# A change to a kernel

A Trainium2 kernel in raw Bass. Each change is traced through the code before it is run; then its result is given, and at the end why.

## The inputs

From the reference program:

~~~python
kernel_name = 'mk_seq_postln_d2_jaxref_r8_ea76f7'
~~~

The reference program's inputs, by name, type and shape:

~~~text
L0_attn_inputs: float32 [4, 512, 128]
L0_attn_ln_gamma: float32 [128]
L0_attn_ln_beta: float32 [128]
L0_attn_Wq: float32 [16, 16]
L0_attn_bq: float32 [16]
L0_attn_Wk: float32 [16, 16]
L0_attn_bk: float32 [16]
L0_attn_Wv: float32 [16, 16]
L0_attn_bv: float32 [16]
L0_attn_Wp: float32 [16, 16]
L0_attn_u_bias: float32 [8, 16]
L0_attn_v_bias: float32 [8, 16]
L0_attn_Wo: float32 [128, 128]
L0_attn_bo: float32 [128]
L0_ffn_rms_w: float32 [128]
L0_ffn_gate_w: float32 [8, 128]
L0_ffn_W1: float32 [8, 128, 512]
L0_ffn_b1: float32 [8, 512]
L0_ffn_W2: float32 [8, 512, 128]
L0_ffn_b2: float32 [8, 128]
L1_attn_W_in: float32 [128, 512]
L1_attn_b_in: float32 [512]
L1_attn_conv_w: float32 [256, 1, 3]
L1_attn_conv_b: float32 [256]
L1_attn_Wa: float32 [256, 256]
L1_attn_ba: float32 [256]
L1_attn_Wb: float32 [256, 256]
L1_attn_bb: float32 [256]
L1_attn_Wc: float32 [256, 256]
L1_attn_bc: float32 [256]
L1_attn_Wo: float32 [256, 128]
L1_attn_bo: float32 [128]
L1_attn_gamma: float32 [128]
L1_attn_beta: float32 [128]
L1_ffn_router_w: float32 [128, 14]
L1_ffn_w1: float32 [14, 128, 256]
L1_ffn_b1: float32 [14, 256]
L1_ffn_w2: float32 [14, 256, 128]
L1_ffn_b2: float32 [14, 128]
~~~

## The kernel

This version passes the check below. Parts that the changes do not touch are left out, as marked.

~~~python
from contextlib import ExitStack
import numpy as np
import concourse.bass as bass
from concourse import mybir
from concourse.alu_op_type import AluOpType as ALU
F32 = mybir.dt.float32
I32 = mybir.dt.int32
U32 = mybir.dt.uint32
ACT = mybir.ActivationFunctionType
AX = mybir.AxisListType
P = 128
B, S, D = 4, 512, 128
TB = S // P
NTOK = B * TB
H, DH = 8, 16
HG = 4
NG = H // HG
SCALE = float(D) ** -0.5
E0, F0 = 8, 512
E1, F1 = 14, 256
INNER = 256
NC = INNER // P
# ... lines 23 to 28 stand in the diff
NT0, NT1 = slot_tiles(E0), slot_tiles(E1)
WW0 = F0 + F0 + F0 // P + D
WW1 = F1 + F1 + F1 // P + D
def columns(fields):
    at, out = 0, {}
    for name, width in fields:
# ... lines 35 to 37 left out
FIELDS_A = [("ident", P), ("tri", P), ("wq", P), ("wk0", P), ("wk1", P), ("wv", 2 * D), ("m1_0", P), ("m2_0", P),
            ("m1_1", P), ("m2_1", P), ("wp", P), ("pem", H), ("gamma", 1), ("beta", 1), ("bq", 1), ("v", 1),
            ("pmask", 2), ("bk0", 1), ("bk1", 1), ("u0", 1), ("u1", 1), ("v0", 1), ("v1", 1), ("bv", 2 * D), ("bo", D),
# ... lines 41 to 51 stand in the diff
COL_B, WIDE_B = columns(FIELDS_E)
COL_R, WIDE_R = columns(FIELDS_R)
def plan_attention():
    jobs, plan = [], []
    def put(event):
        if event[0] == "job":
            jobs.append(event[1:])
            plan.append(("job", len(jobs) - 1))
        else:
            plan.append(event)
    per = NG * 2 * TB
# ... lines 63 to 69 stand in the diff
    for i in range(TB):
        put(("delta", 0, i))
    at(0, ("job", "v", 0))
# ... lines 73 to 75 left out
    for b in range(1, B):
        base = per * (b - 1)
        first = 3 if b == 1 else 0
# ... lines 79 to 92 left out
    for b in range(B):
        base = per * b
# ... lines 95 to 97 left out
        at(base + 22, ("job", "out", b), ("post", b))
        at(base + 23, ("post2", b))
        at(base + 25, ("rms", b))
# ... lines 101 to 108 stand in the diff
            plan.append(("values", s // TB - 1, s % TB))
            if (s // TB - 1) % 2 == 1 and s % TB == TB - 1:
                plan.append(("ctx", (s // TB - 1) // 2))
# ... lines 112 to 117 left out
        if s + 2 < STEPS:
            plan.append(("score", s + 2))
# ... lines 120 to 129 stand in the diff
    return plan
def plan_recurrence():
    head = {0: [("normed", 0)], 1: [("z", 0), ("in", 0), ("normed", 1)],
            2: [("conv", 0), ("normed", 2)], 3: [("normed", 3)]}
    plan = plan_after_experts(0, lambda b: head[b])
    for b in range(B + 1):
# ... lines 136 to 143 left out
        if b + 1 < B:
            plan += [("conv", b + 1)]
        if b >= 1:
            plan += [("x3", b - 1), ("router", b - 1)]
# ... lines 148 to 154 stand in the diff
    number = {j: k for k, j in enumerate(jobs)}
    power = {e: k + 1 for k, e in enumerate(e for e in plan if e[0] in ("stats", "post", "rms"))}
    variance = {e: k + 1 for k, e in enumerate(e for e in plan if e[0] in ("stats", "post"))}
    middle = plan_recurrence()
    final = plan_after_experts(1)
# ... lines 160 to 168 stand in the diff
        def sb(name, shape, dt=F32):
            return ctx.enter_context(nc.sbuf_tensor(name, shape, dt))
        def sem(name):
            return ctx.enter_context(nc.semaphore(name))
        banks = ctx.enter_context(nc.psum_tensor("banks", [P, 8, 512], F32))
        bank = [banks[:, i, :] for i in range(8)]
        ca = sb("ca", [P, WIDE_A])
        cb = sb("cb", [P, WIDE_B])
        def A(name, rows=slice(None)):
            at, w = COL_A[name]
            return ca[rows, at:at + w]
        def C(name, a=0, n=None, rows=slice(None)):
            at, w = COL_B[name]
            return cb[rows, at + a:at + a + (w - a if n is None else n)]
# ... lines 183 to 187 left out
        at = WIDE_T
# ... lines 189 to 203 left out
        wp0 = arena2[:, 0:E0 * WW0]
        att = arena2[:, E0 * WW0:E0 * WW0 + ATT2]
        arena3 = sb("arena3", [P, 2 * 2 * TB * S])
        probT = arena3[:, :].rearrange("p (r j t q) -> p r j t q", r=2, j=2, t=TB)
        cr2 = arena3[:, 0:WIDE_R]
        def R(name, a=0, n=None, rows=slice(None)):
# ... lines 210 to 217 stand in the diff
        beside = 2 * TB * H * HP
        delta = att[:, beside:beside + TB * HG * P].rearrange("p (i j c) -> p i j c", i=TB, j=HG)
# ... lines 220 to 224 left out
        t1 = sb("t1", [P, S])
        t2 = sb("t2", [P, S])
        t3 = sb("t3", [P, S])
# ... lines 228 to 230 left out
        yb = work[:, RING * F0:RING * (F0 + D)].rearrange("p (r d) -> p r d", r=RING)
# ... lines 232 to 236 left out
        wqT = t3[:, 0:P]
# ... lines 238 to 244 left out
        sta = sb("sta", [P, NTOK, 6])
        mva = sb("mva", [P, 2, NTOK, 2])
        rstda = sb("rstda", [P, 2, NTOK])
# ... lines 248 to 264 stand in the diff
            n = int(np.prod(dims))
            v = arena2[:, rec_at[0]:rec_at[0] + n]
# ... lines 267 to 279 left out
        s_ca = sem("s_ca")
        s_ct = sem("s_ct")
# ... lines 282 to 288 stand in the diff
        s_xbo = sem("s_xbo")
        s_set = sem("s_set")
        s_pow = sem("s_pow")
        s_gstep = sem("s_gstep")
        s_v = sem("s_v")
# ... lines 294 to 303 left out
        s_outd = sem("s_outd")
# ... lines 305 to 311 left out
        s_vset = sem("s_vset")
        s_cr = sem("s_cr")
# ... lines 314 to 322 stand in the diff
        s_ystore = [[sem(f"s_ystore{l}_{r}") for r in range(RING)] for l in range(2)]
        s_xT = [sem(f"s_xT{l}") for l in range(2)]
# ... lines 325 to 329 left out
        s_yb = [sem(f"s_yb{l}") for l in range(2)]
        s_z1 = sem("s_z1")
        s_turn = sem("s_turn")
        s_took = sem("s_took")
# ... lines 334 to 350 left out
        DA, PT, CTX, JOB = bank[4], bank[5], bank[6], bank[7]
# ... lines 352 to 364 left out
        def after(name, *where):
            return done[number[(name, *where)]]
        block = ctx.enter_context(nc.Block())
        @block.sync
        def _(eng):
            eng.dma_start(xa[:, 0:TB, :], x_view[:, 0:TB, :]).then_inc(s_x[0], 16)
            eng.dma_start(ca[:, :], ca_in[:, :]).then_inc(s_ca, 16)
# ... lines 372 to 409 stand in the diff
            eng.wait_ge(s_store, 16 * B)
        @block.gpsimd
        def _(eng):
            eng.memset(half[:, :], -0.5).then_inc(s_set, 1)
            eng.memset(zeros[:, :], 0.0).then_inc(s_set, 1)
            eng.memset(xnT[:, S:QW], 0.0).then_inc(s_set, 1)
# ... lines 416 to 421 left out
            def rsqrt(var, dst, width, scale, eps, need):
                eng.wait_ge(*need)
                if steps[0]:
                    eng.wait_ge(s_gstep, steps[0])
                eng.tensor_scalar(dst, var, scale, eps, ALU.mult, ALU.add).then_inc(s_gstep, 1)
# ... lines 427 to 435 stand in the diff
                    for g in range(NG):
                        eng.tensor_tensor(T(f"kb{g}"), T(f"kb{g}"), T(f"ka{g}"), ALU.subtract).then_inc(s_kd, 1)
                elif kind == "normz" and b:
                    eng.wait_ge(s_job, number[("zT", b - 1)] + 1)
                    eng.wait_ge(s_pow, power[("stats", b)])
# ... lines 441 to 477 left out
                    eng.tensor_tensor(delta[:, i, :, :], A("ident").unsqueeze(1).broadcast_to([P, HG, P]),
                                      corr[:, b % 2, i, g * HG:(g + 1) * HG].unsqueeze(2).broadcast_to([P, HG, P]),
                                      ALU.mult).then_inc(s_delta, 1)
                elif kind == "post":
                    rsqrt(mv[:, 1, :, 1], rstd[:, 1, :], TB, 1.0, 1e-5, (s_var, variance[e]))
                elif kind == "post2":
                    eng.wait_ge(s_pow, power[("post", b)])
                    for t in range(TB):
                        eng.tensor_scalar(xb[:, b * TB + t, :], xb[:, b * TB + t, :], mv[:, 1, t, 0:1],
                                          rstd[:, 1, t:t + 1], ALU.subtract, ALU.mult).then_inc(s_x1, 1)
# ... lines 488 to 514 stand in the diff
                    deviations(0, kind, b, 1)
                elif kind == "u":
                    for c in range(NC):
                        eng.wait_ge(s_uf, NC * b + c + 1)
                        eng.wait_ge(s_rsg, NC * b + c + 1)
                        eng.tensor_tensor(uu[:, r, c, :], uu[:, r, c, :], sg[:, r, c, :], ALU.mult).then_inc(s_u, 1)
                elif kind == "gate":
                    for c in range(NC):
                        eng.wait_ge(s_ract, 3 * (NC * b + c) + 2)
                        eng.tensor_tensor(gb[:, r, c, :], gb[:, r, c, :], uu[:, r, c, :], ALU.mult).then_inc(s_bu, 1)
                elif kind == "scan":
                    for c in range(NC):
                        eng.wait_ge(s_scan, NC * b + c + 1)
                        eng.wait_ge(s_ract, 3 * (NC * b + c) + 3)
# ... lines 529 to 539 stand in the diff
            for kind, *w in plan:
# ... lines 541 to 579 left out
                elif kind == "rms":
                    b = w[0]
                    for t in range(b * TB, b * TB + TB):
                        eng.wait_ge(s_x1, t + 1)
                        if t:
# ... lines 585 to 593 stand in the diff
                    eng.wait_ge(s_h[l], m + 1)
                    if not first:
# ... lines 596 to 600 left out
                    tile(m, m % RING, m < RING)
# ... lines 602 to 608 stand in the diff
                if kind == "in":
# ... lines 610 to 628 left out
                elif kind == "gate":
                    for c in range(NC):
                        for q, (dst, f, bias) in enumerate(((ga, ACT.Sigmoid, "ba"), (gb, ACT.Sigmoid, "bb"),
                                                            (gc, ACT.Tanh, "bc"))):
                            eng.wait_ge(s_rg, 3 * (NC * b + c) + q + 1)
                            if b >= 2:
# ... lines 635 to 638 left out
                                if q == 2:
# ... lines 640 to 652 stand in the diff
                    p, i = divmod(s, TB)
# ... lines 654 to 708 left out
                elif kind == "job":
# ... lines 710 to 770 left out
                    elif name == "out":
                        eng.wait_ge(*after("cxT", a[0]))
                        eng.wait_ge(s_wo, 1)
                        for t in range(TB):
                            mm = eng.matmul(bk[:, t * D:(t + 1) * D], cxT[:, t * P:(t + 1) * P], wo[:, :],
                                            start=True, stop=True)
                    elif name == "xT":
                        eng.wait_ge(s_xn2, TB * (a[0] + 1))
                        for t in range(TB):
                            mm = eng.transpose(bk[:, t * P:(t + 1) * P], xc[:, a[0] * TB + t, :], ident)
                    elif name == "logits":
                        eng.wait_ge(*after("xT", a[0]))
                        eng.wait_ge(s_cb, 16)
# ... lines 784 to 803 stand in the diff
                    if not first:
                        eng.wait_ge(s_act[l], (m - (RING - 1)) * CH)
                    for c in range(CH):
                        mm = eng.matmul(bank[r][:, c * P:(c + 1) * P], wbuf[:, r, c * P:(c + 1) * P], xTs[:, r, :],
                                        start=True, stop=True)
                    mm.then_inc(s_h[l], 1)
                def result(m, r, first):
# ... lines 811 to 813 left out
                    for c in range(CH):
                        mm = eng.matmul(bank[3 + r][:, 0:D], hT[:, r, c * P:(c + 1) * P],
# ... lines 816 to 823 left out
                with eng.Fori(2, nt // RING) as it:
                    for r in range(RING):
                        transpose(it * RING + r, r, it)
                        hidden(it * RING + (r - 1), (r - 1) % RING, False)
                        result(it * RING + (r - 2), (r - 2) % RING, False)
# ... lines 829 to 835 stand in the diff
                if (kind, b) in turn and turn[(kind, b)] > 1:
                    eng.wait_ge(s_took, turn[(kind, b)] - 1)
                if kind == "in":
                    eng.wait_ge(s_z1, TB * (b + 1))
                    for t in range(TB):
                        mm = eng.transpose(bank[6][:, t * P:(t + 1) * P], z[:, t, :], ident)
# ... lines 842 to 862 left out
                elif kind == "out":
# ... lines 864 to 866 left out
                    for t in range(TB):
                        eng.matmul(bank[7][:, t * P:(t + 1) * P], ident, R("bo1"), start=True, stop=False)
                        for k in range(NC):
                            mm = eng.matmul(bank[7][:, t * P:(t + 1) * P], ga[:, r, k, t * P:(t + 1) * P],
                                            R("wo1", k * D, D), start=False, stop=(k == NC - 1))
                    mm.then_inc(s_ro, 1)
                elif kind == "router":
                    eng.wait_ge(s_x3, TB * (b + 1))
                    for t in range(TB):
                        mm = eng.transpose(bank[6][:, t * P:(t + 1) * P], xb[:, b * TB + t, :], ident)
                    mm.then_inc(s_turn, 1)
                elif kind == "logits":
                    eng.wait_ge(s_took, turn[("router", b)])
                    for t in range(TB):
# ... lines 881 to 887 stand in the diff
            last = [None]
            tally = {}
            def count(s):
                tally[s.name] = tally.get(s.name, 0) + 1
                last[0] = (s, tally[s.name])
                return s
            def own():
                eng.wait_ge(*last[0])
# ... lines 896 to 903 left out
            eng.tensor_copy(sel.rearrange("p (j d) -> p j d", j=HG),
                            A("ident").rearrange("p (j d) -> p j d", j=HG)[:, :, 0:DH]).then_inc(count(s_v), 1)
            def stats(rows, half_, sem_out):
                own()
                for t in range(TB):
                    eng.bn_stats(st[:, t, :], rows(t)).then_inc(count(s_v), 1)
# ... lines 910 to 917 stand in the diff
                    stats(lambda t: xa[:, b * TB + t, :], 0, s_var)
# ... lines 919 to 964 left out
                elif kind == "job" and jobs[w[0]][0] not in by_act:
# ... lines 966 to 1024 left out
                    elif name == "out":
                        b = a[0]
                        eng.wait_ge(s_xbo, b + 1)
                        eng.tensor_tensor(xb[:, b * TB:(b + 1) * TB, :], bk.rearrange("p (t d) -> p t d", t=TB),
                                          xb[:, b * TB:(b + 1) * TB, :], ALU.add).then_inc(count(s_outd), 1)
                    elif name == "xT":
                        if a[0]:
                            eng.wait_ge(s_job, number[("logits", a[0] - 1)] + 1)
# ... lines 1033 to 1111 stand in the diff
                    if not first:
                        eng.wait_ge(s_y[l], m - (RING - 1))
                        eng.wait_ge(s_yb[l], m - (RING - 1))
                    eng.tensor_copy(wbuf[:, r, 0:width], wp[:, bass.ds(off, width)]).then_inc(s_wb[l], 1)
# ... lines 1116 to 1141 left out
            def stats_of(rows, k, tiles):
# ... lines 1143 to 1146 left out
                for t in tiles:
                    eng.bn_aggr(mva[:, k, t, :], sta[:, t, :]).then_inc(count(s_var if t == tiles[-1] else s_v), 1)
            def normed_of(dst, rows, k, tiles, sem_each):
                own()
                for t in tiles:
# ... lines 1152 to 1165 stand in the diff
                    own()
                    eng.memset(pj[:, r, c, 0:2], 0.0).then_inc(count(s_v), 1)
            for kind, b in middle:
# ... lines 1169 to 1227 left out
                elif kind == "router":
                    eng.wait_ge(s_turn, turn[(kind, b)])
                    if b:
                        eng.wait_ge(s_turn, turn[("logits", b - 1)])
                    own()
# ... lines 1233 to 1242 stand in the diff
                if kind == "sum":
                    returned(1, b, tiles)
                elif kind == "normed":
                    eng.wait_ge(s_pow, npow + place_of[(1, "sum", b)])
                    normed_of(lambda t: xc[:, t, :], xc, 0, tiles, s_fin)
def kernel(**inputs):
# ... lines 1249 to 1277 left out
    pem, pmask = np.zeros((P, H), f32), np.zeros((P, 2), f32)
# ... lines 1279 to 1320 left out
    for l, (E, nt) in enumerate(((E0, NT0), (E1, NT1))):
# ... lines 1322 to 1327 left out
    def experts(w1, b1, w2, b2):
        E, _, F = w1.shape
# ... lines 1330 to 1337 left out
    args = [nc.dram_tensor(n + "_in", v.shape, F32, kind="ExternalInput").ap() for n, v in arrays.items()]
    args.append(nc.dram_tensor("out", (B, S, D), F32, kind="ExternalOutput").ap())
# ... lines 1340 to 1342 left out
~~~

## The check

Each version is built for the chip and then run in the instruction-level simulator with its race detector on. The run must end, and the outputs must be finite and agree with the reference within bounds. A version can fail by a data race, a semaphore race, a deadlock, NaN or inf, wrong values, a read of memory that it has not written, or a refusal by the build. The simulator fills memory that was never written with NaN and refuses most reads of bytes that still belong to an earlier tile.

## Change 1, to the kernel above

~~~diff
--- before.py
+++ after.py
@@ -23,6 +23,8 @@
 RING = 3
 HP = 32
 STEPS = B * NG * 2 * TB
+DW = D + 1
+REGION = B * S
 def slot_tiles(experts):
     most = (B * S + experts * (P - 1)) // P
     return -(-most // RING) * RING
@@ -41,11 +43,11 @@
             ("wo0", D), ("wo1", D)]
 FIELDS_T = [("cos0", S), ("cos1", S), ("sin0", S), ("sin1", S), ("ka0", S), ("ka1", S), ("kb0", S), ("kb1", S)]
 FIELDS_E = [("upper", P), ("ones", P), ("rms", D), ("gate", E0),
-            ("rev0", NTOK * E0), ("run0", NTOK * E0), ("thr0", NTOK * E0), ("slot0", NT0 * E0)]
+            ("rev0", NTOK * E0), ("thr0", NTOK * E0), ("slot0", NT0 * E0)]
 FIELDS_R = [("bo1", D), ("gamma1", 1), ("beta1", 1), ("win", 2 * INNER), ("bin", 2 * NC), ("cw", NC * 3), ("cb", NC),
             ("wa", NC * INNER), ("wb", NC * INNER), ("wc", NC * INNER), ("ba", NC), ("bb", NC), ("bc", NC),
             ("wo1", NC * D), ("router", E1),
-            ("rev1", NTOK * E1), ("run1", NTOK * E1), ("thr1", NTOK * E1), ("slot1", NT1 * E1)]
+            ("rev1", NTOK * E1), ("thr1", NTOK * E1), ("slot1", NT1 * E1)]
 FIELDS_B = FIELDS_E + FIELDS_R
 COL_A, WIDE_A = columns(FIELDS_A)
 COL_T, WIDE_T = columns(FIELDS_T)
@@ -63,7 +65,7 @@
     later = {}
     def at(step, *events):
         later.setdefault(step, []).extend(events)
-    for e in (("stats", 0), ("normz", 0), ("kd", 0), ("job", "pem", 0), ("job", "wqT", 0), ("job", "fold", 0),
+    for e in (("stats", 0), ("normz", 0), ("ids", 0), ("kd", 0), ("job", "pem", 0), ("job", "wqT", 0), ("job", "fold", 0),
               ("job", "bias", 0), ("job", "zT", 0), ("job", "t1", 0, 0), ("job", "t2", 0, 0), ("job", "k", 0, 0),
               ("kb", 0, 0), ("q", 0, 0), ("job", "corr", 0)):
         put(e)
@@ -101,8 +103,10 @@
         at(base + 28, ("xn2", b))
         at(base + 30, ("job", "xT", b))
         at(base + 31, ("job", "logits", b))
+        at(base + 32, ("job", "rank", b))
+        at(base + 33, ("scatter", b))
     plan += [("score", 0), ("exp", 0, 0), ("exp", 0, 1), ("score", 1)]
-    for s in range(STEPS + 2 * per):
+    for s in range(STEPS + 2 * per + 2):
         if s < STEPS:
             plan.append(("turn", s, 0))
         if TB <= s < STEPS + TB:
@@ -120,10 +124,8 @@
     assert not later, later
     return jobs, plan
 def plan_after_experts(l, steps_of=lambda b: [("normed", b)]):
-    plan = [("gather", 0), ("gather", 1), ("sum", 0)]
+    plan = [("sum", 0)]
     for b in range(1, B + 1):
-        if b + 1 < B:
-            plan.append(("gather", b + 1))
         if b < B:
             plan.append(("sum", b))
         plan += steps_of(b - 1)
@@ -148,7 +150,7 @@
         if b < B:
             plan += [("scan", b)]
         if b >= 1:
-            plan += [("logits", b - 1)]
+            plan += [("logits", b - 1), ("rank", b - 1), ("scatter", b - 1)]
     return plan
 def build(nc, x_in, ca_in, ct_in, cb_in, wp0_in, wp1_in, out):
     jobs, plan = plan_attention()
@@ -160,9 +162,9 @@
     order = [(0, *e) for e in middle if e[0] in ("sum", "normed", "out")]
     order += [(1, *e) for e in final if e[0] == "sum"]
     place_of = {e: k + 1 for k, e in enumerate(order)}
-    turn = {e: k + 1 for k, e in enumerate(e for e in middle if e[0] in ("in", "router", "logits"))}
-    xs = [nc.dram_tensor(f"slots_in_{l}", (n * P, D), F32, kind="Internal").ap() for l, n in ((0, NT0), (1, NT1))]
-    ys = [nc.dram_tensor(f"slots_out_{l}", (n * P, D), F32, kind="Internal").ap() for l, n in ((0, NT0), (1, NT1))]
+    turn = {e: k + 1 for k, e in enumerate(e for e in middle if e[0] in ("in", "router", "logits", "rank"))}
+    xs = [nc.dram_tensor(f"regions_{l}", ((E + 1) * REGION, DW), F32, kind="Internal").ap() for l, E in ((0, E0), (1, E1))]
+    ys = [nc.dram_tensor(f"returned_{l}", (B * S + P, D), F32, kind="Internal").ap() for l in range(2)]
     x_view = x_in.rearrange("b (t p) d -> p (b t) d", p=P)
     out_view = out.rearrange("b (t p) d -> p (b t) d", p=P)
     with ExitStack() as ctx:
@@ -210,8 +212,9 @@
             at, w = COL_R[name]
             return cr2[rows, at + a:at + a + (w - a if n is None else n)]
         xa = sb("xa", [P, NTOK, D])
-        xb = sb("xb", [P, NTOK, D])
-        xc = sb("xc", [P, NTOK, D])
+        xbw = sb("xb", [P, NTOK, DW])
+        xcw = sb("xc", [P, NTOK, DW])
+        xb, xc = xbw[:, :, 0:D], xcw[:, :, 0:D]
         z = sb("z", [P, TB, D])
         xnT = sb("xnT", [P, QW])
         vv = att[:, 0:2 * TB * H * HP].rearrange("p (r t d) -> p r t d", r=2, t=TB)
@@ -248,17 +251,22 @@
         half = sb("half", [P, NTOK])
         junk = sb("junk", [P, D])
         xnT2 = sb("xnT2", [P, S])
-        slotcmp = t1[0:1, :]
         ssq = sb("ssq", [P, NTOK])
-        zeros = sb("zeros", [P, D])
+        zeros = sb("zeros", [P, DW])
         lg = sb("lg", [P, NTOK * E1])
-        rt = [arena3[:, WIDE_R + i * NTOK * E1:WIDE_R + (i + 1) * NTOK * E1] for i in range(5)]
-        assert WIDE_R + 5 * NTOK * E1 + RING * D <= 4 * TB * S
+        assert WIDE_R + RING * DW <= 4 * TB * S
+        pick = sb("pick", [P, TB * E1])
+        each = TB + 1
+        own_flat, upto_flat, run = (sb(n, [P, E1 * each]) for n in ("own", "upto_tile", "run"))
+        own_, upto_tile = (v[:, :].rearrange("p (e i) -> p e i", i=each) for v in (own_flat, upto_flat))
         sm = sb("sm", [P, 6, NTOK])
         pos = sb("pos", [P, NTOK], I32)
-        tex = sb("tex", [1, NT1])
+        rowsum = sb("rowsum", [P, 1])
+        tab = sb("tab", [1, 4, NT1])
         offs = sb("offs", [1, NT1], I32)
-        xt = arena3[:, 4 * TB * S - RING * D:4 * TB * S].rearrange("p (r d) -> p r d", r=RING)
+        rows_at = sb("rows_at", [1, NT1], I32)
+        back = sb("back", [P, RING], I32)
+        xt = arena3[:, 4 * TB * S - RING * DW:4 * TB * S].rearrange("p (r d) -> p r d", r=RING)
         xTs = t2[:, 0:RING * P].rearrange("p (r q) -> p r q", r=RING)
         rec_at = [0]
         def rec(*dims):
@@ -282,7 +290,12 @@
         s_cb = sem("s_cb")
         s_w0 = sem("s_w0")
         s_w1 = sem("s_w1")
-        s_zs = sem("s_zs")
+        s_zs = [sem(f"s_zs{l}") for l in range(2)]
+        s_ids = sem("s_ids")
+        s_pick = [sem(f"s_pick{l}") for l in range(2)]
+        s_pos = [sem(f"s_pos{l}") for l in range(2)]
+        s_tab = [sem(f"s_tab{l}") for l in range(2)]
+        s_back = [sem(f"s_back{l}") for l in range(2)]
         s_z = sem("s_z")
         s_x1 = sem("s_x1")
         s_xn2 = sem("s_xn2")
@@ -314,9 +327,7 @@
         s_wo = sem("s_wo")
         s_var = sem("s_var")
         s_sq = sem("s_sq")
-        s_rt = sem("s_rt")
         s_rte = sem("s_rte")
-        s_rtp = sem("s_rtp")
         s_disp = [sem(f"s_disp{l}") for l in range(2)]
         s_gath = [[sem(f"s_gath{l}_{b}") for b in range(B)] for l in range(2)]
         s_xload = [[sem(f"s_xload{l}_{r}") for r in range(RING)] for l in range(2)]
@@ -372,38 +383,40 @@
             eng.dma_start(ct, ct_in[:, :]).then_inc(s_ct, 16)
             eng.dma_start(xa[:, TB:, :], x_view[:, TB:, :]).then_inc(s_x[1], 16)
             eng.dma_start(cb[:, :], cb_in[:, 0:WIDE_B]).then_inc(s_cb, 16)
-            eng.dma_start(wp0, wp0_in[:, :]).then_inc(s_w0, 16)
-            eng.wait_ge(s_set, 3)
-            for l, nt in ((0, NT0), (1, NT1)):
-                for m in range(0, nt, 3):
-                    eng.dma_start(xs[l][m * P:(m + 3) * P, :].rearrange("(t p) d -> p t d", p=P),
-                                  zeros[:, :].unsqueeze(1).broadcast_to([P, 3, D])).then_inc(s_zs, 16)
-            def expert_rows(l, nt):
+            eng.wait_ge(s_ids, 1)
+            for l, E in ((0, E0), (1, E1)):
+                for k in range(E + 1):
+                    eng.dma_start(xs[l][k * REGION:(k + 1) * REGION, :].rearrange("(t p) d -> p t d", p=P),
+                                  zeros[:, :].unsqueeze(1).broadcast_to([P, NTOK, DW])).then_inc(s_zs[l], 16)
+                if l == 0:
+                    eng.dma_start(wp0, wp0_in[:, :]).then_inc(s_w0, 16)
+            def expert_rows(l, E, nt):
                 def load(m, r):
+                    at_row = eng.value_load(rows_at[0:1, bass.ds(m, 1)], min_val=0, max_val=(E + 1) * REGION - P)
+                    eng.dma_start(xt[:, r, :], xs[l][bass.ds(at_row, P), :]).then_inc(s_xload[l][r], 16)
+                def again(m, r):
                     eng.wait_ge(s_xT[l], m - RING + 1)
-                    eng.dma_start(xt[:, r, :], xs[l][bass.ds(m * P, P), :]).then_inc(s_xload[l][r], 16)
-                def store(m, r):
-                    eng.wait_ge(s_yb[l], m + 1)
-                    eng.dma_start(ys[l][bass.ds(m * P, P), :], yb[:, r, :]).then_inc(s_ystore[l][r], 16)
+                    eng.wait_ge(s_back[l], m - RING + 1)
+                    load(m, r)
                 eng.wait_ge(s_disp[l], 16 * NTOK)
+                eng.wait_ge(s_tab[l], 2)
+                for m in range(2 * RING):
+                    (again if m >= RING else load)(m, m % RING)
+                with eng.Fori(2, nt // RING) as it:
+                    for r in range(RING):
+                        again(it * RING + r, r)
                 for r in range(RING):
-                    eng.dma_start(xt[:, r, :], xs[l][r * P:(r + 1) * P, :]).then_inc(s_xload[l][r], 16)
-                for m in range(2 * RING):
-                    load(m + RING, m % RING)
-                    if m >= 2:
-                        store(m - 2, (m - 2) % RING)
-                with eng.Fori(2, nt // RING - 1) as it:
-                    for r in range(RING):
-                        load(it * RING + (r + RING), r)
-                        store(it * RING + (r - 2), (r - 2) % RING)
-                for m in range(nt - RING - 2, nt):
-                    store(m, m % RING)
+                    eng.wait_ge(s_ystore[l][r], 16 * (nt // RING))
+                for b in range(B):
+                    eng.dma_start(xa[:, b * TB:(b + 1) * TB, :],
+                                  ys[l][b * S:(b + 1) * S, :].rearrange("(t p) d -> p t d", p=P)).then_inc(s_gath[l][b], 16)
             eng.wait_ge(s_pv, NPAIR * TB)
             eng.dma_start(cr2, cb_in[:, WIDE_B:WIDE_B + WIDE_R]).then_inc(s_cr, 16)
-            eng.wait_ge(*after("logits", B - 1))
+            eng.wait_ge(*after("rank", B - 1))
             eng.dma_start(wp1, wp1_in[:, :]).then_inc(s_w1, 16)
-            expert_rows(0, NT0)
-            expert_rows(1, NT1)
+            eng.wait_ge(s_xbo, B)
+            expert_rows(0, E0, NT0)
+            expert_rows(1, E1, NT1)
             for b in range(B):
                 eng.wait_ge(s_fin, TB * (b + 1))
                 eng.dma_start(out_view[:, b * TB:(b + 1) * TB, :], xc[:, b * TB:(b + 1) * TB, :]).then_inc(s_store, 16)
@@ -427,9 +440,17 @@
                 steps[0] += 1
                 eng.wait_ge(s_gstep, steps[0])
                 eng.tensor_tensor(dst, dst, half[:, 0:width], ALU.pow).then_inc(s_pow, 1)
+            def scatter(l, b, rows_from):
+                eng.wait_ge(s_zs[l], 16 * ((E0, E1)[l] + 1))
+                eng.wait_ge(s_pos[l], b + 1)
+                for t in range(b * TB, (b + 1) * TB):
+                    eng.indirect_dma_start(xs[l][:, :], bass.IndirectOffsetOnAxis(ap=pos[:, t:t + 1], axis=0),
+                                           rows_from[:, t, :], None).then_inc(s_disp[l], 16)
             for e in plan:
                 kind, b = e[0], e[1]
-                if kind == "stats":
+                if kind == "scatter":
+                    scatter(0, b, xcw)
+                elif kind == "stats":
                     rsqrt(mv[:, 0, :, 1], rstd[:, 0, :], TB, 1.0, 1e-5, (s_var, variance[e]))
                 elif kind == "kd":
                     eng.wait_ge(s_ct, 16)
@@ -488,27 +509,35 @@
                 elif kind == "rms":
                     rsqrt(ssq[:, b * TB:(b + 1) * TB], rstd[:, 2, :], TB, 1.0 / D, 1e-6, (s_sq, TB * (b + 1)))
             nvar = len(variance)
-            def move(l, rows_from, ready):
-                eng.wait_ge(s_zs, 16 * ((NT0 + NT1) // 3))
-                eng.wait_ge(*ready)
-                for t in range(NTOK):
-                    eng.indirect_dma_start(xs[l][:, :], bass.IndirectOffsetOnAxis(ap=pos[:, t:t + 1], axis=0),
-                                           rows_from[:, t, :], None).then_inc(s_disp[l], 16)
-                for r in range(RING):
-                    eng.wait_ge(s_ystore[l][r], 16 * ((NT0, NT1)[l] // RING))
-            def gather(l, b):
-                for t in range(b * TB, (b + 1) * TB):
-                    eng.indirect_dma_start(xa[:, t, :], None, ys[l][:, :],
-                                           bass.IndirectOffsetOnAxis(ap=pos[:, t:t + 1], axis=0))\
-                       .then_inc(s_gath[l][b], 16)
+            def results(l, nt):
+                def tokens(m, r, turn):
+                    eng.wait_ge(s_xload[l][r], 16 * (turn + 1))
+                    if not isinstance(turn, int) or turn:
+                        eng.wait_ge(s_ystore[l][r], 16 * turn)
+                    eng.tensor_copy(back[:, r:r + 1], xt[:, r, D:DW].bitcast(I32)).then_inc(s_back[l], 1)
+                def store(m, r):
+                    eng.wait_ge(s_yb[l], m + 1)
+                    eng.wait_ge(s_back[l], m + 1)
+                    eng.indirect_dma_start(ys[l][:, :], bass.IndirectOffsetOnAxis(ap=back[:, r:r + 1], axis=0),
+                                           yb[:, r, :], None).then_inc(s_ystore[l][r], 16)
+                for m in range(2 * RING):
+                    tokens(m, m % RING, m // RING)
+                    if m >= 2:
+                        store(m - 2, (m - 2) % RING)
+                with eng.Fori(2, nt // RING) as it:
+                    for r in range(RING):
+                        tokens(it * RING + r, r, it)
+                        store(it * RING + (r - 2), (r - 2) % RING)
+                for m in (nt - 2, nt - 1):
+                    store(m, m % RING)
             def deviations(l, kind, b, k):
                 tiles = slice(b * TB, (b + 1) * TB)
                 rsqrt(mva[:, k, tiles, 1], rstda[:, k, tiles], TB, 1.0, 1e-5, (s_var, nvar + place_of[(l, kind, b)]))
-            move(0, xc, (s_rt, 4))
+            results(0, NT0)
             for kind, b in middle:
                 r = b % 2
-                if kind == "gather":
-                    gather(0, b)
+                if kind == "scatter":
+                    scatter(1, b, xbw)
                 elif kind in ("sum", "out"):
                     deviations(0, kind, b, 0)
                 elif kind == "normed":
@@ -529,11 +558,9 @@
                         eng.tensor_tensor(ga[:, r, c, :], ga[:, r, c, :], gc[:, r, c, :], ALU.mult).then_inc(s_cy, 1)
                         eng.wait_ge(s_cy, 2 * (NC * b + c) + 1)
                         eng.tensor_tensor(ga[:, r, c, :], ga[:, r, c, :], uu[:, r, c, :], ALU.add).then_inc(s_cy, 1)
-            move(1, xb, (s_rt, 8))
+            results(1, NT1)
             for kind, b in final:
-                if kind == "gather":
-                    gather(1, b)
-                elif kind == "sum":
+                if kind == "sum":
                     deviations(1, kind, b, 0)
         @block.scalar
         def _(eng):
@@ -585,9 +612,9 @@
                             eng.wait_ge(s_sq, t)
                         eng.activation(junk[:, :], xb[:, t, :], ACT.Square, accum_out=ssq[:, t:t + 1])\
                            .then_inc(s_sq, 1)
-            def router_exp(l, E, need):
-                eng.wait_ge(s_rt, need)
-                eng.activation(rt[1][:, 0:NTOK * E], rt[0][:, 0:NTOK * E], ACT.Exp).then_inc(s_rte, 1)
+            def router_exp(l, E):
+                eng.wait_ge(s_pick[l], B)
+                eng.activation(lg[:, 0:NTOK * E], lg[:, 0:NTOK * E], ACT.Exp).then_inc(s_rte, 1)
             def experts(l, nt, F, func):
                 CH = F // P
                 def tile(m, r, first):
@@ -602,7 +629,7 @@
                 with eng.Fori(2, nt // RING) as it:
                     for r in range(RING):
                         tile(it * RING + r, r, False)
-            router_exp(0, E0, 1)
+            router_exp(0, E0)
             experts(0, NT0, F0, ACT.Silu)
             for kind, b in middle:
                 r = b % 2
@@ -640,13 +667,23 @@
                                     eng.wait_ge(s_cy, 2 * (NC * (b - 2) + c) + 1)
                             eng.activation(dst[:, r, c, :], bank[4 + (3 * (NC * b + c) + q) % 2][:, :], f,
                                            bias=R(bias, c, 1)).then_inc(s_ract, 1)
-            router_exp(1, E1, 5)
+            router_exp(1, E1)
             experts(1, NT1, F1, ACT.Gelu)
         @block.tensor
         def _(eng):
             ident = A("ident")
             eng.wait_ge(s_ca, 16)
             used = {}
+            def ranks(l, b, into):
+                E = (E0, E1)[l]
+                into_te = into[:, 0:TB * E].rearrange("p (t e) -> p t e", t=TB)
+                eng.wait_ge(s_pick[l], b + 1)
+                eng.matmul(into_te, C("upper"), own_[:, 0:E, 1:TB + 1].rearrange("p e t -> p t e"), start=True, stop=False)
+                mm = eng.matmul(into_te, C("ones"), upto_tile[:, 0:E, 0:TB].rearrange("p e t -> p t e"),
+                                start=False, stop=True)
+                if b == B - 1:
+                    mm = eng.matmul(into[:, TB * E:(TB + 1) * E], C("ones"), upto_tile[:, 0:E, TB], start=True, stop=True)
+                return mm
             for kind, *w in plan:
                 if kind == "score":
                     s = w[0]
@@ -784,20 +821,16 @@
                         for t in range(TB):
                             mm = eng.matmul(bk[:, t * E0:(t + 1) * E0], xnT2[:, t * P:(t + 1) * P], C("gate"),
                                             start=True, stop=True)
+                    elif name == "rank":
+                        mm = ranks(0, a[0], bk)
                     mm.then_inc(s_job, 1)
-            def counts(l, E):
-                eng.wait_ge(s_rt, 4 * l + 2)
-                eng.matmul(bank[0][:, 0:NTOK * E], C("upper"), rt[2][:, 0:NTOK * E], start=True, stop=True)\
-                   .then_inc(s_rtp, 1)
-                eng.matmul(bank[1][:, 0:NTOK * E], C("ones"), rt[2][:, 0:NTOK * E], start=True, stop=True)\
-                   .then_inc(s_rtp, 1)
             def experts(l, nt, F):
                 CH = F // P
                 def transpose(m, r, it):
                     eng.wait_ge(s_xload[l][r], (it + 1) * 16)
                     if not (isinstance(m, int) and m == 0):
                         eng.wait_ge(s_xTs[l], m)
-                    eng.transpose(bank[6][:, 0:P], xt[:, r, :], ident).then_inc(s_xT[l], 1)
+                    eng.transpose(bank[6][:, 0:P], xt[:, r, 0:D], ident).then_inc(s_xT[l], 1)
                 def hidden(m, r, first):
                     eng.wait_ge(s_xTs[l], m + 1)
                     eng.wait_ge(s_wb[l], m + 1)
@@ -829,7 +862,6 @@
                 hidden(nt - 1, RING - 1, False)
                 result(nt - 2, RING - 2, False)
                 result(nt - 1, RING - 1, False)
-            counts(0, E0)
             experts(0, NT0, F0)
             for kind, b in middle:
                 r = b % 2
@@ -881,7 +913,9 @@
                         mm = eng.matmul(bank[6][:, t * E1:(t + 1) * E1], xnT2[:, t * P:(t + 1) * P], R("router"),
                                         start=True, stop=True)
                     mm.then_inc(s_turn, 1)
-            counts(1, E1)
+                elif kind == "rank":
+                    eng.wait_ge(s_took, turn[("logits", b)])
+                    ranks(1, b, bank[6]).then_inc(s_turn, 1)
             experts(1, NT1, F1)
         @block.vector
         def _(eng):
@@ -910,8 +944,107 @@
                 own()
                 for t in range(TB):
                     eng.bn_aggr(mv[:, half_, t, :], st[:, t, :]).then_inc(count(sem_out if t == TB - 1 else s_v), 1)
+            def by_tile(v, E):
+                return v.rearrange("p (t e) -> p t e", e=E)
+            def over_e(v, E):
+                return v.unsqueeze(2).broadcast_to([P, TB, E])
+            top, total, best, place = sm[:, 0, 0:TB], sm[:, 1, :], sm[:, 2, 0:TB], sm[:, 3, 0:TB]
+            def choose(l, b, logits, freed):
+                E = (E0, E1)[l]
+                N = TB * E
+                K = (C, R)[l]
+                mine = own_[:, 0:E, :]
+                part = lg[:, b * N:(b + 1) * N]
+                own()
+                if b == 0:
+                    eng.memset(mine[:, :, 0:1], 0.0).then_inc(count(s_v), 1)
+                eng.tensor_reduce(top, by_tile(logits, E), AX.X, ALU.max).then_inc(count(s_v), 1)
+                own()
+                eng.tensor_tensor(by_tile(part, E), by_tile(logits, E), over_e(top, E), ALU.subtract)\
+                   .then_inc(count(freed), 1)
+                own()
+                eng.scalar_tensor_tensor(out=pick[:, 0:N], in0=part, scalar=0.0, in1=K(f"rev{l}", 0, N),
+                                         op0=ALU.is_ge, op1=ALU.mult).then_inc(count(s_v), 1)
+                own()
+                eng.tensor_reduce(best, by_tile(pick[:, 0:N], E), AX.X, ALU.max).then_inc(count(s_v), 1)
+                own()
+                eng.tensor_tensor(mine[:, :, 1:TB + 1].rearrange("p e t -> p t e"), by_tile(pick[:, 0:N], E),
+                                  over_e(best, E), ALU.is_equal).then_inc(count(s_v), 1)
+                own()
+                eng.tensor_tensor_scan(upto_flat[:, 0:E * each], run[:, 0:E * each], own_flat[:, 0:E * each], 0.0,
+                                       ALU.mult, ALU.add).then_inc(count(s_pick[l]), 1)
+            def put_in_place(l, b, found, freed):
+                E = (E0, E1)[l]
+                N = TB * E
+                own()
+                eng.tensor_tensor(by_tile(pick[:, 0:N], E), by_tile(found[:, 0:N], E),
+                                  own_[:, 0:E, 1:TB + 1].rearrange("p e t -> p t e"), ALU.mult).then_inc(count(freed), 1)
+                own()
+                eng.tensor_reduce(place, by_tile(pick[:, 0:N], E), AX.X, ALU.add).then_inc(count(s_v), 1)
+                own()
+                eng.scalar_tensor_tensor(out=pos[:, b * TB:(b + 1) * TB], in0=best, scalar=float(REGION), in1=place,
+                                         op0=ALU.mult, op1=ALU.add).then_inc(count(s_pos[l]), 1)
+                if b < B - 1:
+                    eng.tensor_copy(own_[:, 0:E, 0:1], upto_tile[:, 0:E, TB:TB + 1]).then_inc(count(s_v), 1)
+            def tabulate(l, totals, nt, width):
+                E = (E0, E1)[l]
+                K = (C, R)[l]
+                first = slice(0, 1)
+                ntile, upto = sm[0:1, 4, 0:E], sm[0:1, 5, 0:E]
+                tex, before, rest, region = (tab[:, i, 0:nt] for i in range(4))
+                over = t1[0:1, 0:E * NTOK].rearrange("p (e i) -> p e i", e=E)
+                slots = t1[0:1, 0:nt * E].rearrange("p (m e) -> p m e", e=E)
+                held = t3[0:1, 0:nt * E].rearrange("p (m e) -> p m e", e=E)
+                number_of = K(f"slot{l}", rows=first).rearrange("p (m e) -> p m e", e=E)
+                own()
+                eng.tensor_tensor(over, totals.unsqueeze(2).broadcast_to([1, E, NTOK]),
+                                  K(f"thr{l}", rows=first).rearrange("p (e i) -> p e i", e=E), ALU.is_gt)\
+                   .then_inc(count(s_v), 1)
+                own()
+                eng.tensor_reduce(ntile, over, AX.X, ALU.add).then_inc(count(s_v), 1)
+                own()
+                eng.tensor_tensor_scan(upto, C("ones", 0, E, rows=first), ntile, 0.0, ALU.mult, ALU.add)\
+                   .then_inc(count(s_v), 1)
+                own()
+                eng.tensor_tensor(slots, upto.unsqueeze(1).broadcast_to([1, nt, E]), number_of, ALU.is_le)\
+                   .then_inc(count(s_v), 1)
+                own()
+                eng.tensor_reduce(tex, slots, AX.X, ALU.add).then_inc(count(s_v), 1)
+                eng.tensor_tensor(held, slots, ntile.unsqueeze(1).broadcast_to([1, nt, E]), ALU.mult)\
+                   .then_inc(count(s_v), 1)
+                own()
+                eng.tensor_scalar(offs[:, 0:nt], tex, float(E - 1), float(width), ALU.min, ALU.mult)\
+                   .then_inc(count(s_tab[l]), 1)
+                eng.tensor_scalar(region, tex, float(-REGION), float(E * REGION), ALU.mult, ALU.add).then_inc(count(s_v), 1)
+                eng.tensor_reduce(before, held, AX.X, ALU.add).then_inc(count(s_v), 1)
+                own()
+                eng.tensor_tensor(rest, number_of[:, :, 0], before, ALU.subtract).then_inc(count(s_v), 1)
+                own()
+                eng.scalar_tensor_tensor(out=rows_at[:, 0:nt], in0=rest, scalar=float(P), in1=region,
+                                         op0=ALU.mult, op1=ALU.add).then_inc(count(s_tab[l]), 1)
+            def gates(l, E):
+                own()
+                eng.wait_ge(s_rte, l + 1)
+                eng.tensor_reduce(total, lg[:, 0:NTOK * E].rearrange("p (i e) -> p i e", e=E), AX.X, ALU.add)\
+                   .then_inc(count(s_v), 1)
+                own()
+                eng.reciprocal(sm[:, 4, :], total).then_inc(count(s_v), 1)
+                own()
             for kind, *w in plan:
-                if kind == "stats":
+                if kind == "ids":
+                    eng.tensor_reduce(rowsum[:, :], A("tri"), AX.X, ALU.add).then_inc(count(s_v), 1)
+                    own()
+                    eng.wait_ge(s_set, 2)
+                    eng.tensor_scalar(zeros[:, D:DW].bitcast(I32), rowsum[:, :], float(B * S - 1), None, ALU.add)\
+                       .then_inc(count(s_ids), 1)
+                    eng.wait_ge(s_cb, 16)
+                    eng.memset(run[:, :], 1.0).then_inc(count(s_v), 1)
+                    own()
+                    eng.memset(run[:, :].rearrange("p (e i) -> p e i", i=each)[:, :, 0:1], 0.0).then_inc(count(s_v), 1)
+                    for rows in (xcw, xbw):
+                        eng.tensor_scalar(rows[:, :, D].bitcast(I32), C("thr0", 0, NTOK), rowsum[:, 0:1], -1.0,
+                                          ALU.add, ALU.add).then_inc(count(s_v), 1)
+                elif kind == "stats":
                     b = w[0]
                     if b < 2:
                         eng.wait_ge(s_x[b], 16)
@@ -1033,79 +1166,10 @@
                         eng.tensor_copy(xnT2[:, :], bk).then_inc(count(s_outd), 1)
                     elif name == "logits":
                         b = a[0]
-                        eng.tensor_copy(lg[:, b * TB * E0:(b + 1) * TB * E0], bk[:, 0:TB * E0])\
-                           .then_inc(count(s_outd), 1)
-            def route(l, E, nt, width, logits):
-                N = NTOK * E
-                K = (C, R)[l]
-                def ie(v):
-                    return v[:, 0:N].rearrange("p (i e) -> p i e", e=E)
-                def ei(v):
-                    return v[:, 0:N].rearrange("p (e i) -> p i e", e=E)
-                def over_e(v):
-                    return v.unsqueeze(2).broadcast_to([P, NTOK, E])
-                top, total, best, place = sm[:, 0, :], sm[:, 1, :], sm[:, 2, :], sm[:, 3, :]
-                weight = sm[:, 4, :]
-                ntile, upto = sm[:, 5, 0:E], sm[:, 0, 0:E]
-                own()
-                eng.tensor_reduce(top, ie(logits), AX.X, ALU.max).then_inc(count(s_v), 1)
-                own()
-                eng.tensor_tensor(ie(rt[0]), ie(logits), over_e(top), ALU.subtract).then_inc(count(s_rt), 1)
-                own()
-                eng.scalar_tensor_tensor(out=rt[3][:, 0:N], in0=rt[0][:, 0:N], scalar=0.0, in1=K(f"rev{l}"),
-                                         op0=ALU.is_ge, op1=ALU.mult).then_inc(count(s_v), 1)
-                own()
-                eng.tensor_reduce(best, ie(rt[3]), AX.X, ALU.max).then_inc(count(s_v), 1)
-                own()
-                eng.tensor_tensor(ei(rt[2]), ie(rt[3]), over_e(best), ALU.is_equal).then_inc(count(s_rt), 1)
-                eng.wait_ge(s_rte, l + 1)
-                own()
-                eng.tensor_reduce(total, ie(rt[1]), AX.X, ALU.add).then_inc(count(s_v), 1)
-                own()
-                eng.reciprocal(weight, total).then_inc(count(s_v), 1)
-                eng.wait_ge(s_rtp, 2 * l + 2)
-                own()
-                eng.tensor_tensor_scan(rt[3][:, 0:N], K(f"run{l}"), bank[1][:, 0:N], 0.0, ALU.mult, ALU.add)\
-                   .then_inc(count(s_v), 1)
-                own()
-                eng.tensor_tensor(rt[4][:, 0:N], rt[3][:, 0:N], bank[0][:, 0:N], ALU.add).then_inc(count(s_v), 1)
-                own()
-                eng.tensor_tensor(rt[4][:, 0:N], rt[4][:, 0:N], bank[1][:, 0:N], ALU.subtract).then_inc(count(s_v), 1)
-                counts = rt[3][:, 0:N].rearrange("p (e i) -> p e i", e=E)[:, :, NTOK - 1:NTOK]
-                eng.tensor_tensor(rt[1][:, 0:N].rearrange("p (e i) -> p e i", e=E),
-                                  counts.broadcast_to([P, E, NTOK]),
-                                  K(f"thr{l}").rearrange("p (e i) -> p e i", e=E), ALU.is_gt).then_inc(count(s_v), 1)
-                own()
-                eng.tensor_reduce(ntile, rt[1][:, 0:N].rearrange("p (e i) -> p e i", e=E), AX.X, ALU.add)\
-                   .then_inc(count(s_v), 1)
-                own()
-                eng.tensor_tensor_scan(upto, C("ones", 0, E), ntile, 0.0, ALU.mult, ALU.add).then_inc(count(s_v), 1)
-                own()
-                ends = rt[1][0:1, 0:E * NTOK]
-                M = nt * E
-                eng.tensor_tensor(slotcmp[0:1, 0:M].rearrange("p (m e) -> p m e", e=E),
-                                  sm[0:1, 0, 0:E].unsqueeze(1).broadcast_to([1, nt, E]),
-                                  K(f"slot{l}", rows=slice(0, 1)).rearrange("p (m e) -> p m e", e=E), ALU.is_le)\
-                   .then_inc(count(s_v), 1)
-                own()
-                eng.tensor_reduce(tex[:, 0:nt], slotcmp[0:1, 0:M].rearrange("p (m e) -> p m e", e=E), AX.X, ALU.add)\
-                   .then_inc(count(s_v), 1)
-                own()
-                eng.tensor_scalar(offs[:, 0:nt], tex[:, 0:nt], float(E - 1), float(width), ALU.min, ALU.mult)\
-                   .then_inc(count(s_rt), 1)
-                eng.tensor_tensor(ntile, upto, ntile, ALU.subtract).then_inc(count(s_v), 1)
-                own()
-                eng.scalar_tensor_tensor(out=rt[3][:, 0:N].rearrange("p (e i) -> p e i", e=E),
-                                         in0=ntile.unsqueeze(2).broadcast_to([P, E, NTOK]), scalar=float(P),
-                                         in1=rt[4][:, 0:N].rearrange("p (e i) -> p e i", e=E),
-                                         op0=ALU.mult, op1=ALU.add).then_inc(count(s_v), 1)
-                own()
-                eng.tensor_tensor(rt[4][:, 0:N], rt[3][:, 0:N], rt[2][:, 0:N], ALU.mult).then_inc(count(s_v), 1)
-                own()
-                eng.tensor_reduce(place, ei(rt[4]), AX.X, ALU.add).then_inc(count(s_v), 1)
-                own()
-                eng.tensor_copy(pos[:, :], place).then_inc(count(s_rt), 1)
-                own()
+                        eng.wait_ge(s_cb, 16)
+                        choose(0, b, bk[:, 0:TB * E0], s_outd)
+                    elif name == "rank":
+                        put_in_place(0, a[0], bk, s_outd)
             def experts(l, nt, F, width, wp):
                 def fetch(m, r, first):
                     off = eng.value_load(offs[0:1, bass.ds(m, 1)], min_val=0, max_val=((E0, E1)[l] - 1) * width)
@@ -1152,14 +1216,15 @@
                     eng.tensor_scalar(dst(t), rows[:, t, :], mva[:, k, t, 0:1], rstda[:, k, t:t + 1],
                                       ALU.subtract, ALU.mult).then_inc(count(sem_each), 1)
             def returned(l, b, tiles):
-                eng.wait_ge(s_gath[l][b], 16 * TB)
+                eng.wait_ge(s_gath[l][b], 16)
                 own()
                 for t in tiles:
                     eng.scalar_tensor_tensor(out=xc[:, t, :], in0=xa[:, t, :], scalar=sm[:, 4, t:t + 1],
                                              in1=xb[:, t, :], op0=ALU.mult, op1=ALU.add).then_inc(count(s_v), 1)
                 stats_of(xc, 0, tiles)
             npow = len(power)
-            route(0, E0, NT0, WW0, lg)
+            tabulate(0, JOB[0:1, TB * E0:(TB + 1) * E0], NT0, WW0)
+            gates(0, E0)
             experts(0, NT0, F0, WW0, wp0)
             for r in range(2):
                 for c in range(NC):
@@ -1233,10 +1298,12 @@
                     eng.tensor_copy(xnT2[:, :], bank[6][:, :]).then_inc(count(s_took), 1)
                 elif kind == "logits":
                     eng.wait_ge(s_turn, turn[(kind, b)])
-                    own()
-                    eng.tensor_copy(lg[:, b * TB * E1:(b + 1) * TB * E1], bank[6][:, 0:TB * E1])\
-                       .then_inc(count(s_took), 1)
-            route(1, E1, NT1, WW1, lg)
+                    choose(1, b, bank[6][:, 0:TB * E1], s_took)
+                elif kind == "rank":
+                    eng.wait_ge(s_turn, turn[(kind, b)])
+                    put_in_place(1, b, bank[6], s_took)
+            tabulate(1, bank[6][0:1, TB * E1:(TB + 1) * E1], NT1, WW1)
+            gates(1, E1)
             experts(1, NT1, F1, WW1, wp1)
             for kind, b in final:
                 tiles = range(b * TB, (b + 1) * TB)
~~~

### Trace

1. Hunks in order.
- `DW` = 129, `REGION` = 2048; fields `run0`, `run1` dropped.
- Plans gain `ids`, job `rank`, `scatter` and lose `gather`; `turn` gains `rank`.
- `xs[l]` is (E+1)·2048 rows × 129; `ys[l]` is 2176 rows.
- SBUF: `xbw`, `xcw`, `zeros`, `xt` are 129 wide; new `pick`, `own_`, `upto_tile`, `run`, `rowsum`, `tab`, `rows_at`, `back`; `rt` gone.
- Semaphores: `s_zs[l]`, `s_ids`, `s_pick`, `s_pos`, `s_tab`, `s_back` in; `s_rt`, `s_rtp` out.
- Sync: fills, `load`/`again`, plain gathers into `xa`.
- GpSimd: `scatter`, `tokens`, `store`.
- ScalarE: exp in place on `lg`. TensorE: `ranks` into JOB or `bank[6]`.
- VectorE: `choose`, `put_in_place`, `tabulate`, `gates`, `ids`.

2. Are the inputs of `ids` loaded? `A("tri")` is read on VectorE. Line 905 already reads `A("ident")` there, so `ca` was needed earlier, but the wait itself is in lines left out. `zeros[:, D]` is written after `s_set >= 2`, which includes the memset of `zeros`. `thr0` follows `s_cb >= 16`. With `tri` row sums p+1 and `thr0` = 128·i, ids are 128i+p and pad ids 2048+p, at most 2175. The host values are left out. The fills follow `s_ids >= 1`.

3. Neighbours inside `ids`: `memset(run, 1.0)`, `own()`, then the strided memset, so the two are ordered. The scan that reads `run` comes after many `own()` waits on `s_v`. The two id writes precede later VectorE increments, among them `s_pos`, on which `scatter` waits.

4. Scatter indices. `rev` is taken as E−e, since `tabulate` sets `region = (E − tex)·REGION`. Then `pos = best·2048 + place` with best in 1..8 and place ≤ 2047, so the maximum is 18431 of 9·2048 = 18432 rows. Spare tiles have tex = E and region 0. For l=0, NT0 = 24 and at least 16 tiles are used, so rest ≤ 7 and rows stay inside region 0, which holds only pad ids. For l=1, NT1 = 30 (29 rounded up) and rest ≤ 13, last row 13·128+127 = 1791, inside as well. Pad ids differ per partition, so each store has unique indices.

5. Do the counts meet? `s_zs[0]` reaches 16·9 and `s_zs[1]` 16·15, matching `16 * (E + 1)`. `s_disp[l]` totals 4·4·16 = 256. `s_tab[l]` gets 2. `s_gath[l][b]` gets one DMA, waited at 16. The attention loop runs to 64+32+1 = 97; the last new event is at 48+33 = 81. No total falls short.

6. Ring order, l=0. Load 3 needs `s_xT >= 1` and `s_back >= 1`; `tokens(0)` needs only load 0. GpSimd runs tokens 0,1,2, store 0, tokens 3 (needs `s_ystore[0] >= 16`, just issued, and load 3), store 1. Store m needs `s_yb >= m+1`; TensorE's result m follows transpose m+2, which needs load m+2, which needs `s_back >= m`. Tokens m−1 precedes store m in GpSimd's order, so no cycle forms. In trip it=2, r=0: tokens(6) waits `s_ystore[0] >= 32` (stores 0 and 3, both issued earlier). The last trip it=7 stores up to 21; the tail stores 22 and 23. Each ring slot totals 8·16.

7. Can different increments meet `s_back`? It is incremented only by GpSimd copies. The Trainium skill, "GPSIMD Engine Reference", says the cores are not barriered between consecutive instructions, but each core is FIFO and completion needs all eight. Copies therefore complete in order, and `s_back >= m+1` names copy m. The `s_xload[l][r]` semaphores have one DMA in flight each, because load m+3 follows transpose m and tokens m, both of which waited on the previous value.

8. Can two stores race on the pad rows of `ys`? Every partly filled or spare tile scatters its empty rows to `ys[l]` rows 2048+p. Store m and store m+1 use different semaphores. Before store m+1, GpSimd runs tokens(m+3), which waits `s_ystore[m % 3] >= 16·((m+3)//3)`. For m=0: tokens(3) waits `s_ystore[0] >= 16`, so store 0 is complete, then store 1 issues. For m=3: tokens(6) waits for 32 on slot 0, then store 4. In the loop each store follows completion of its predecessor.

9. The tail has no such step. After tokens(23) (waiting `s_ystore[2] >= 112`, store 20) comes store 21, then `for m in (nt - 2, nt - 1): store(m, ...)`. Stores 22 and 23 wait only on `s_yb` and `s_back`. `s_yb >= 23` may come after a wait on `s_ystore` for slot 1's previous use (store 19), never for store 21. Tiles 21 to 23 are spare or partial: eight experts over 2048 tokens use at most 23 tiles, so tile 23 is always spare and writes all rows 2048..2175. Tile 22 is spare too, or holds pad rows unless exactly full. Both DMAs write the same `ys[0]` rows. The Trainium skill, "DMA: Bandwidth & Descriptors", states that two DMAs through one engine or queue are not ordered without a wait on the first's semaphore. This is an unordered write-write on DRAM.

10. Earlier access: `choose(0, b+1)` overwrites `own_`, `upto_tile` and `best`. The `ranks` matmuls of batch b finish before `put_in_place(b)`, through the job wait in lines left out, and `put_in_place(b)` precedes `choose(b+1)` 16 steps later. The carry copy into `own_[:, :, 0]` is followed by `own()` in `choose`. `pos` for l=1 is rewritten after all of experts 0, which followed `s_disp[0] >= 256`.

11. PSUM in `ranks`, layer 0: 32 columns, then columns 32..39 with `start=True` after the first group has ended; that clears bits only, and the data stays. Each VectorE op has one PSUM input. `tabulate` reads JOB after the last rank job.

12. `sm[0:1, 4, 0:E]` (ntile) and `sm[:, 4, :]` (weights): `gates` writes after the `own()` chain that ends `tabulate`. For l=1 all `returned(0, …)` reads come earlier on VectorE. `lg` exp waits `s_pick[l] >= 4`, after `choose`'s last read of it.

13. Gathers into `xa` follow `s_xbo >= B` and all stores of that layer. For l=1 they follow `s_disp[1]`, hence all layer-0 sums. `xt` grows 3 columns while `rt` and `run1` vanish; SBUF growth is about 2 KiB, and the total cannot be formed. `rows_at` is read by the sync engine after `s_tab >= 2`; for l=1 it is rewritten long after layer 0's loads. Whether the builder accepts int32 outputs and the 3-D moving operand rests on no printed rule against them.

14. Weighing. Counts, bounds and ring waits close. The fault found is step 9: stores 21, 22 and 23 of layer 0 write the same pad rows of `ys[0]` with no semaphore between them, on every schedule. The values there are never read, so the outputs are unharmed; the failure depends on the detector comparing indirect writes to DRAM from one queue. A refusal at build over the new operands is possible but unsupported by printed lines. The forecast is a data race, with a pass next most likely.

Verdict before the run: it fails with a data race (chance of passing: 42 in 100).

### Result

The version failed with a data race.

~~~text
RaceCondition: Single-core race (core 0)
WRITE(returned_0) without proper synchronization with prior op WRITE(returned_0) that updates s_ystore0_0 to 128, but this WRITE only waited on s_ystore0_0 >= 112. Both are SDMA packets (numbered per (queue, engine) ring, over the whole run, in the order their producers registered them): prior is packet #37 on SWDGE queue 0 (qPoolDynamic) engine 0; current is packet #38 on SWDGE queue 0 (qPoolDynamic) engine 0: same ring (engine 0), but no packet from #37 up to (not including) #38 carries DMB or WB, and a bit on the later packet itself orders nothing before it. Remedy: DMB or WB on the earlier [cut]
Prior Instruction I-866 :  PL DMACopy out=[dt.float32@returned_0_set:[[128, 2176], [1, 128]]] in=[dt.float32@work_set+1536:[[2048, 128], [1, 128]], dt.int32@back_set:[[3, 128], [1, 1]], R[Pool_last_index_864]] queue=qPoolDynamic mode=Copy oob_is_err=True cce_op=AluOpType.bypass single_packet=False ant_dge_precooked=False  update:S[s_ystore0_0]+=16
Current Instruction I-873 :  PL DMACopy out=[dt.float32@returned_0_set:[[128, 2176], [1, 128]]] in=[dt.float32@work_set+1664:[[2048, 128], [1, 128]], dt.int32@back_set+1:[[3, 128], [1, 1]], R[Pool_last_index_871]] queue=qPoolDynamic mode=Copy oob_is_err=True cce_op=AluOpType.bypass single_packet=False ant_dge_precooked=False  update:S[s_ystore0_1]+=16
~~~

## Trying a fix

Step 9 found this: I-866 is store 21, raising `s_ystore0_0` to 128; I-873 is store 22, ordered only behind 112. Store 23 behind 22, and layer 1's tail, share the slip. Each tail store must wait for its predecessor's full count.

~~~diff
--- before.py
+++ after.py
@@ -530,4 +530,5 @@
                         store(it * RING + (r - 2), (r - 2) % RING)
                 for m in (nt - 2, nt - 1):
+                    eng.wait_ge(s_ystore[l][(m - 1) % RING], 16 * (nt // RING))
                     store(m, m % RING)
             def deviations(l, kind, b, k):
~~~

Both tile counts are multiples of three, so the predecessors nt-3 and nt-2 are the last stores of slots 0 and 1. Their counts reach 128 in layer 0 and 160 in layer 1, exactly what the new waits name, and both stores are already issued, so no deadlock arises. Earlier stores are ordered through `tokens`. The remaining risk is a second fault in the recurrence or layer 1, which the stopped run never reached; a pass is more likely. Chance of passing: 80 in 100.

The patched version passed the check.

With both added waits the reported race is gone, and the check finds no other fault; the patched version was not run on a chip. The patch cures the fault: the last stores are now really ordered. It gives up their overlap. `results` serves both layers, so both tails are mended, though neither wait was tested alone. The cause's "must wait" is too strong: separate dump rows for the tail's pad ids would also remove the shared writes.

## Why change 1 failed

The tail issues stores that write the same pad rows with no wait between them on the first one's completion semaphore. The message reports it for stores 21 and 22: one ring does not order the later write after the earlier one. The Trainium skill, "DMA: Bandwidth & Descriptors", says that sharing a queue or an engine does not order two DMAs, and that a kernel orders them by waiting on the first one's completion semaphore. Before the change each store wrote its own rows, `bass.ds(m * P, P)`, so none was needed. Only the checker objects: the loads into `xa` read rows 0 to 2047 alone, so the contested pad rows reach no output.

The trace in hindsight. Step 9 decided it, building on step 8.

False: step 10, "16 steps later": `rank` b stands at base+32 and `logits` b+1 at base+47, 15 steps. Step 9, "Tiles 21 to 23 are spare or partial": with 23 tiles used, tile 21 can be full; tiles 22 and 23 always hold pad rows. Step 14 repeats it when it has store 21 write pad rows "on every schedule". Step 13, "about 2 KiB": the printed tiles add 423 four-byte columns and `run0` frees 128 in `cb`, a growth of about 1.2 KiB.

Settled: step 14's doubts; the build accepted the operands, and the detector compares indirect writes from one queue. Steps 2 and 4 guessed `tri`, `thr0` and `rev`. Step 9's `s_yb` remark and step 10's job wait rested on left-out lines. The trace named no second fault, and the patched version's pass showed none.

To carry over. When indirect stores send padding to shared dump rows, check that any two stores that can write the same row are ordered, for instance by a wait on the earlier one's completion semaphore, directly or through a chain of such waits, or give them separate rows. Include the stores after the loop, where the step that supplied that wait may be absent.
